# A change to a kernel

A Trainium2 kernel in raw Bass. Each change is traced through the code before it is run; then its result is given, and at the end why.

## The inputs

From the reference program:

~~~python
kernel_name = 'mk_macaron_d1_jaxref_r8_f4b648'
~~~

The reference program's inputs, by name, type and shape:

~~~text
L0_attn_x: float32 [4, 1024, 128]
L0_attn_wq: float32 [128, 128]
L0_attn_wk: float32 [128, 128]
L0_attn_wv: float32 [128, 256]
L0_attn_wg: float32 [128, 256]
L0_attn_wo: float32 [256, 128]
L0_ffn_w_freq_real: float32 [128, 128]
L0_ffn_w_freq_imag: float32 [128, 128]
L0_ffn_bias: float32 [128]
~~~

## The kernel

This version passes the check below. Lines that stand in the diff are not repeated here, as marked.

~~~python
import numpy as np
import concourse.bass as bass
from concourse import mybir
from contextlib import ExitStack
BATCHES, SEQ, D = 4, 1024, 128
HEADS, KEY, VAL = 8, 16, 32
PAIRS = HEADS // 2
CHUNK = 128
CHUNKS = SEQ // CHUNK
TILES = BATCHES * CHUNKS
QK = 2 * HEADS * KEY
VW = HEADS * VAL
VA = VAL + 1
LN_EPS = 1e-5
RMS_EPS = 1e-5
STEP = BATCHES
DEPTH = 5
COS_M, SIN_M, NEG_SIN_M, COS_C, CENTRE, IDENT, CAUSAL, BLOCK, PARITY = (
    slice(0, 128), slice(128, 256), slice(256, 384), slice(384, 512), slice(512, 640),
    slice(640, 768), slice(768, 896), slice(896, 896 + HEADS * VA),
    slice(896 + HEADS * VA, 898 + HEADS * VA))
CONST_A = 512
CONST_W = 898 + HEADS * VA
W_RE, W_IM, W_QKVG, W_O, W_BIAS = (
    slice(0, 128), slice(128, 256), slice(256, 256 + QK + 2 * VW),
    slice(1024, 1280), slice(1280, 1408))
WEIGHT_W = 1408
WARM = 26
# ... lines 29 to 41 stand in the diff
            return ctx.enter_context(nc.semaphore(name))
        cst = sb("cst", [128, CONST_W])
        wts = sb("wts", [128, WEIGHT_W])
        rope_t = sb("rope_t", [128, CHUNKS, 2, QK])
        floor_t = sb("floor_t", [128, CHUNKS, HEADS])
# ... lines 47 to 53 stand in the diff
        neg_half = sb("neg_half", [128, HEADS])
        x_in_t = sb("x_in_t", [128, STEP, 2 * D])
        xb = sb("xb", [128, 2, D])
        x1 = sb("x1", [128, STEP, D])
        x2 = sb("x2", [128, 2, D])
        xb2 = sb("xb2", [128, 2, D])
        x1t = sb("x1t", [128, CHUNK])
        x2t = sb("x2t", [128, CHUNK])
        bn = [sb(f"bn{n}", [128, 6]) for n in range(3)]
        mv = [sb(f"mv{n}", [128, 2]) for n in range(3)]
        ve = [sb(f"ve{n}", [128, 2, 1]) for n in range(3)]
        rs = [sb(f"rs{n}", [128, 2, 1]) for n in range(3)]
        term = sb("term", [128, 2, 2, QK])
# ... lines 67 to 74 stand in the diff
        osq = sb("osq", [128, HEADS, VAL])
        ssq = sb("ssq", [128, HEADS])
        ms = sb("ms", [128, HEADS])
        den = sb("den", [128, HEADS])
        w8 = sb("w8", [128, HEADS])
        rstd = sb("rstd", [128, HEADS, 1])
        og = sb("og", [128, 2, HEADS, VAL])
# ... lines 82 to 95 stand in the diff
        s_wffn, s_fourier, s_warm = sem("ffn_weights_in"), sem("fourier_in"), sem("warm_ready")
        s_rope = sem("rope_in")
        s_x = [sem(f"x_in{n}") for n in range(STEP)]
        s_setup_pe, s_setup_act, s_setup_pool = sem("setup_pe"), sem("setup_act"), sem("setup_pool")
        s_setup_dve = sem("setup_dve")
        s_dve_held, s_pe_held = sem("dve_held"), sem("pe_held")
# ... lines 102 to 116 stand in the diff
        s_ve = [sem(f"var_eps{n}") for n in range(3)]
        s_rs = [sem(f"rstd_norm{n}") for n in range(3)]
        def ge(eng, s, value):
            if not isinstance(value, int) or value > 0:
                eng.wait_ge(s, value)
        def upto(t):
            return min(t + 1, TILES) if isinstance(t, int) else t + 1
        def run(eng, slot):
            for s in range(2 * STEP):
                slot(s // STEP, s % STEP, lambda lag: 0 <= s - lag < TILES)
            with eng.Fori(2, CHUNKS) as i:
                for u in range(STEP):
                    slot(i, u, lambda lag: True)
            for s in range(TILES, TILES + DEPTH):
                slot(s // STEP, s % STEP, lambda lag: 0 <= s - lag < TILES)
        def tiles(i, u):
            return [i * STEP + u - lag for lag in range(DEPTH + 1)]
        def chunk_of(i, n):
            return i + n // BATCHES
        block = ctx.enter_context(nc.Block())
        @block.sync
        def _(sp):
            sp.dma_start(cst[:, 0:CONST_A], consts[:, 0:CONST_A]).then_inc(s_fourier, 16)
            for n in range(STEP):
                sp.dma_start(x_in_t[:, n, :], xin[n, :, :]).then_inc(s_x[n], 16)
            sp.dma_start(rope_t[:, 0, :, :],
                         rope[0, :, :].rearrange("p (s n) -> p s n", s=2)).then_inc(s_rope, 16)
            sp.dma_start(floor_t[:, :, :], floor).then_inc(s_floor, 16)
            def slot(i, u, tables, loads, stores):
                _, a, _, _, _, e = tiles(i, u)
                if tables and u == 0:
                    c = chunk_of(i, 0)
                    sp.wait_ge(s_rope, c * 16 + 16)
                    sp.dma_start(rope_t[:, bass.ds(c + 1, 1), :, :],
                                 rope[bass.ds(c + 1, 1), :, :].rearrange("o p (s n) -> p o s n", s=2)
                                 ).then_inc(s_rope, 16)
                if loads:
                    sp.wait_ge(s_bn[0], a + 1)
                    sp.wait_ge(s_xb, a + 1)
                    sp.wait_ge(s_f1, a + 1)
                    at = (u - 1) % STEP
                    sp.dma_start(x_in_t[:, at, :],
                                 xin[bass.ds(a + STEP, 1), :, :].rearrange("o p n -> (o p) n")
                                 ).then_inc(s_x[at], 16)
                if stores:
                    par = (u - 5) % 2
                    sp.wait_ge(s_res, e + 1)
                    sp.dma_start(out[bass.ds(e, 1), :, :].rearrange("o p n -> (o p) n"),
                                 res[:, par, :]).then_inc(s_out[par], 16)
            for s in range(2 * STEP):
                slot(s // STEP, s % STEP, True, s >= 1, s >= DEPTH)
            with sp.Fori(2, CHUNKS - 1) as i:
                for u in range(STEP):
                    slot(i, u, True, True, True)
            for s in range(TILES - STEP, TILES + DEPTH):
                slot(s // STEP, s % STEP, False, s - 1 + STEP < TILES, True)
            for n in range(2):
                sp.wait_ge(s_out[n], 16 * (TILES // 2))
        @block.gpsimd
        def _(pool):
            nc.gpsimd.memset(neg_half[:], -0.5)
            nc.gpsimd.memset(state[:], 0.0)
            nc.gpsimd.memset(v_aug[:, :, :, VAL:VA], 1.0).then_inc(s_setup_pool, 1)
            pool.wait_ge(s_wts, 16)
            nc.gpsimd.tensor_scalar(half_bias[:], wts[:, W_BIAS], 0.5, None,
                                    ALU.mult).then_inc(s_setup_pool, 1)
            pool.wait_ge(s_setup_pool, 2)
            def root(n, t, par):
                pool.wait_ge(s_ve[n], t + 1)
                nc.gpsimd.tensor_tensor(rs[n][:, par, :], ve[n][:, par, :], neg_half[:, 0:1],
                                        ALU.pow).then_inc(s_rs[n], 1)
            def slot(i, u, on):
                p, a, b, c, d, e = tiles(i, u)
                if on(4):
                    ge(pool, s_y, d)
                    pool.wait_ge(s_w8, d + 1)
                    nc.gpsimd.tensor_tensor(rstd[:, :, 0], w8[:], neg_half[:],
                                            ALU.pow).then_inc(s_rstd, 1)
                if on(5):
                    par = (u - 5) % 2
                    ge(pool, s_res, e - 1)
                    root(2, e, par)
                    pool.wait_ge(s_x2, e + 1)
                    nc.gpsimd.tensor_tensor(xb2[:, par, :], x2[:, par, :], half_bias[:],
                                            ALU.add).then_inc(s_xb2, 1)
                if on(2):
                    par = (u - 2) % 2
                    pool.wait_ge(s_term, b + 1)
                    ge(pool, s_st_ps, b - 1)
                    nc.gpsimd.tensor_tensor(qk[:, par, :], term[:, par, 0, :],
                                            term[:, par, 1, :], ALU.add).then_inc(s_qk, 1)
                if on(0):
                    ge(pool, s_x1, p - 1)
                    root(0, p, u % 2)
                    pool.wait_ge(s_x[u % STEP], chunk_of(i, u) * 16 + 16)
                    nc.gpsimd.tensor_tensor(xb[:, u % 2, :], x_in_t[:, u % STEP, 0:D],
                                            half_bias[:], ALU.add).then_inc(s_xb, 1)
                if on(1):
                    ge(pool, s_sg, a - 1)
                    root(1, a, (u - 1) % 2)
                if on(3):
                    pool.wait_ge(s_dst, c + 1)
                    pool.wait_ge(s_o, c + 1)
                    bt = (u - 3) % BATCHES
                    nc.gpsimd.tensor_tensor(state[:, bt, :], state[:, bt, :], d_state[:],
                                            ALU.add).then_inc(s_st, 1)
            run(pool, slot)
        @block.scalar
        def _(act):
            act.dma_start(wts[:, 0:256], weights[:, 0:256]).then_inc(s_wffn, 16)
# ... lines 227 to 240 stand in the diff
                if on(2):
                    act.wait_ge(s_x1t_ps, b + 1)
# ... lines 243 to 251 stand in the diff
                    act.wait_ge(s_rs[1], b + 1)
                    ge(act, s_st_ps, b - 1)
                    nc.scalar.activation(v_aug[:, par, :, 0:VAL],
# ... lines 255 to 271 stand in the diff
                    nc.scalar.activation(osq[:], o_v[:, :, 0:VAL], ACT.Square)
                    nc.scalar.activation(ssq[:], o_v[:, :, VAL], ACT.Square,
                                         scale=RMS_EPS ** 0.5).then_inc(s_osq, 1)
                if on(2):
                    par = (u - 2) % 2
                    act.wait_ge(s_g_ps, b + 1)
                    ge(act, s_og, b - 1)
                    nc.scalar.activation(sg[:, par, :, :],
                                         ps_vg[:, VW:2 * VW].rearrange("p (h d) -> p h d", h=HEADS),
                                         ACT.Silu, scale=rs[1][:, par, :]).then_inc(s_sg, 1)
            run(act, slot)
        @block.vector
        def _(dve):
            nc.vector.memset(warm[:], 1.0).then_inc(s_warm, 1)
            nc.vector.memset(ps_s0[:], 0.0)
            nc.vector.memset(ps_s1[:], 0.0).then_inc(s_setup_dve, 1)
            def stats(n, src):
                nc.vector.bn_stats(bn[n][:], src).then_inc(s_bn[n], 1)
            def aggregate(n, t):
                dve.wait_ge(s_bn[n], t + 1)
                dve.sem_inc(s_dve_held, 1)
                nc.vector.bn_aggr(mv[n][:], bn[n][:]).then_inc(s_mv[n], 1)
            def add_eps(n, t, par):
                dve.wait_ge(s_mv[n], t + 1)
                nc.vector.tensor_scalar(ve[n][:, par, :], mv[n][:, 1:2], LN_EPS, None,
                                        ALU.add).then_inc(s_ve[n], 1)
            def masked(n, c):
                dve.wait_ge(s_sc[n], c + 1)
                nc.vector.tensor_tensor(
                    probs[n][:], ps_s[n][:].rearrange("p (h i) -> p h i", h=PAIRS),
                    cst[:, CAUSAL].rearrange("p (o i) -> p o i", o=1).to_broadcast([128, PAIRS, CHUNK]),
                    ALU.mult).then_inc(s_p[n], 1)
            def slot(i, u, on):
                p, a, b, c, d, e = tiles(i, u)
                if on(5):
                    aggregate(2, e)
                if on(0):
                    dve.wait_ge(s_x[u % STEP], chunk_of(i, u) * 16 + 16)
                    stats(0, x_in_t[:, u % STEP, 0:D])
                if on(5):
                    add_eps(2, e, (u - 5) % 2)
                if on(0):
                    aggregate(0, p)
                if on(2):
                    par, ch = (u - 2) % 2, chunk_of(i, u - 2)
                    if u == 2:
                        dve.wait_ge(s_rope, ch * 16 + 16)
# ... lines 319 to 325 stand in the diff
                                                   ALU.mult, ALU.mult)
                    nc.vector.scalar_tensor_tensor(
                        term[:, par, 1, :].rearrange("p (m two) -> p m two", two=2), swapped,
                        rs[1][:, par, :],
                        rope_t[:, bass.ds(ch, 1), 1, :].rearrange("p o (m two) -> p (o m) two", two=2),
                        ALU.mult, ALU.mult).then_inc(s_term, 1)
# ... lines 332 to 340 stand in the diff
                    add_eps(0, p, u % 2)
                if on(3):
                    if isinstance(c, int) and c == 0:
# ... lines 344 to 354 stand in the diff
                    dve.wait_ge(s_rstd, d + 1)
                    ge(dve, s_yt_ps, d)
                    nc.vector.tensor_tensor(y[:].rearrange("p (h d) -> p h d", h=HEADS),
                                            og[:, (u - 4) % 2, :, :],
                                            rstd[:].to_broadcast([128, HEADS, VAL]),
                                            ALU.mult).then_inc(s_y, 1)
                if on(5):
                    par = (u - 5) % 2
                    dve.wait_ge(s_f2, e + 1)
# ... lines 364 to 370 stand in the diff
                    add_eps(1, a, (u - 1) % 2)
                if on(3):
                    dve.wait_ge(s_o, c + 1)
                    dve.wait_ge(s_sg, c + 1)
                    nc.vector.tensor_tensor(og[:, (u - 3) % 2, :, :], o_v[:, :, 0:VAL],
                                            sg[:, (u - 3) % 2, :, :], ALU.mult).then_inc(s_og, 1)
                    dve.wait_ge(s_st_ps, c + 1)
                    ge(dve, s_st, c)
                    nc.vector.tensor_tensor(d_state[:], ps_s0[:, 0:HEADS * VA],
                                            cst[:, BLOCK], ALU.mult).then_inc(s_dst, 1)
                if on(4):
                    par = (u - 4) % 2
# ... lines 383 to 389 stand in the diff
                    nc.vector.tensor_reduce(ms[:], osq[:], AX.X, ALU.add).then_inc(s_ms, 1)
                    nc.vector.tensor_tensor(
                        den[:], ssq[:],
                        floor_t[:, bass.ds(chunk_of(i, u - 3), 1), :].rearrange("p o h -> p (o h)"),
                        ALU.max).then_inc(s_den, 1)
                if on(4):
                    dve.wait_ge(s_x2, d + 1)
                    stats(2, x2[:, (u - 4) % 2, :])
                if on(3):
                    dve.wait_ge(s_ms, c + 1)
                    dve.wait_ge(s_den, c + 1)
                    ge(dve, s_rstd, c)
                    nc.vector.scalar_tensor_tensor(w8[:], ms[:], 1.0 / VAL, den[:],
                                                   ALU.mult, ALU.add).then_inc(s_w8, 1)
            run(dve, slot)
        @block.tensor
        def _(pe):
# ... lines 407 to 424 stand in the diff
            def centred_projections():
                pe.wait_ge(s_wts, 16)
# ... lines 427 to 441 stand in the diff
                    pair, parity = n + 2 * (h // 2), h % 2
                    at = parity * PAIRS + pair
                    for i in range(0, CHUNK, 32):
                        last = mm(ps_o[i:i + 32, at * VA:(at + 1) * VA], probs[n][:, h, i:i + 32],
                                  v_aug[:, par, at, :], start=False, stop=(n == 1),
                                  skip_group_check=True)
                return last
            def slot(i, u, on):
# ... lines 450 to 521 stand in the diff
                if on(2):
                    pe.wait_ge(s_v, b + 1)
# ... lines 524 to 533 stand in the diff
            run(pe, slot)
def constants():
    f = np.float32
    n = np.arange(D)
    ang = 2.0 * np.pi * ((n[:, None] * n[None, :]) % D) / D
    heads = np.arange(HEADS)
    order = np.concatenate([heads[0::2], heads[1::2]])
    cst = np.zeros((128, CONST_W), f)
    cst[:, COS_M], cst[:, SIN_M], cst[:, NEG_SIN_M] = np.cos(ang), np.sin(ang), -np.sin(ang)
    cst[:, CENTRE] = np.eye(D) - 1.0 / D
    cst[:, COS_C] = np.cos(ang)
    cst[0, COS_C] = 0.0
    cst[:, IDENT] = np.eye(128)
    cst[:, CAUSAL] = n[:, None] <= n[None, :]
    cst[:, BLOCK] = (n[:, None] // KEY == order[None, :]).repeat(VA, 1)
    cst[:, PARITY] = (n[:, None] // KEY) % 2 == np.arange(2)[None, :]
    lin = np.linspace(0.0, 1.0, KEY // 2).astype(f)
    angle = np.repeat(f(1.0) / np.power(f(10000.0), lin), 2).astype(f)
    pos = np.arange(SEQ, dtype=f)
    turn = (pos[:, None] * angle[None, :]).astype(f).astype(np.float64)
    cos, sin = np.cos(turn), np.sin(turn) * np.where(np.arange(KEY) % 2, 1.0, -1.0)
    decay = np.log1p(-np.power(2.0, -5.0 - heads)).astype(f).astype(np.float64)
    grow = np.exp(pos.astype(np.float64)[:, None] * decay[None, :])
    rope = np.empty((SEQ, 2, 2, HEADS, KEY), np.float64)
    for n_, tab in enumerate((cos, sin)):
        rope[:, n_, 0] = tab[:, None, :] * grow[:, :, None]
        rope[:, n_, 1] = tab[:, None, :] / grow[:, :, None] * KEY ** -0.5
    rope = rope.reshape(CHUNKS, CHUNK, 2 * QK).astype(f)
    rows = np.cumsum(grow, axis=0)[:, order]
    floor = (rows * RMS_EPS).reshape(CHUNKS, CHUNK, HEADS).transpose(1, 0, 2)
    return cst, rope, np.ascontiguousarray(floor).astype(f)
def kernel(L0_attn_x, L0_attn_wq, L0_attn_wk, L0_attn_wv, L0_attn_wg, L0_attn_wo,
           L0_ffn_w_freq_real, L0_ffn_w_freq_imag, L0_ffn_bias):
    import concourse.bacc as bacc
    from concourse.bass_utils import run_bass_kernel_spmd
    def by_parity(w):
        return w.reshape(-1, PAIRS, 2, VAL).transpose(0, 2, 1, 3).reshape(-1, VW)
    x = np.asarray(L0_attn_x).reshape(BATCHES, CHUNKS, CHUNK, D).transpose(1, 0, 2, 3)
    x = x.reshape(TILES, CHUNK, D)
    xin = np.ascontiguousarray(np.concatenate([x, x.transpose(0, 2, 1)], axis=2))
    wo = by_parity(np.asarray(L0_attn_wo).T).T.reshape(2, 128, D).transpose(1, 0, 2).reshape(128, 2 * D)
    weights = np.ascontiguousarray(np.concatenate([
        np.asarray(L0_ffn_w_freq_real), np.asarray(L0_ffn_w_freq_imag),
        np.asarray(L0_attn_wq), np.asarray(L0_attn_wk),
        by_parity(np.asarray(L0_attn_wv)), by_parity(np.asarray(L0_attn_wg)), wo,
        np.repeat(np.asarray(L0_ffn_bias).reshape(1, D), 128, axis=0)], axis=1))
    cst, rope, floor = constants()
    nc = bacc.Bacc("TRN2", target_bir_lowering=False, num_devices=1)
    arrays = {"xin": xin, "weights": weights, "consts": cst, "rope": rope, "row_floor": floor}
    aps = [nc.dram_tensor(n, v.shape, mybir.dt.float32, kind="ExternalInput").ap()
           for n, v in arrays.items()]
    out = nc.dram_tensor("out", (TILES, CHUNK, D), mybir.dt.float32, kind="ExternalOutput").ap()
    macaron_kernel(nc, *aps, out)
    got = run_bass_kernel_spmd(nc, [arrays], core_ids=[0]).results[0]["out"]
    return got.reshape(CHUNKS, BATCHES, CHUNK, D).transpose(1, 0, 2, 3).reshape(BATCHES, SEQ, D)
~~~

## The check

Each version is built for the chip and then run in the instruction-level simulator with its race detector on. The run must end, and the outputs must be finite and agree with the reference within bounds. A version can fail by a data race, a semaphore race, a deadlock, NaN or inf, wrong values, a read of memory that it has not written, or a refusal by the build. The simulator fills memory that was never written with NaN and refuses most reads of bytes that still belong to an earlier tile.

## Change 1, to the kernel above

~~~diff
--- before.py
+++ after.py
@@ -29,13 +29,14 @@
 def macaron_kernel(nc: bass.Bass, xin: bass.AP, weights: bass.AP, consts: bass.AP,
                    rope: bass.AP, floor: bass.AP, out: bass.AP):
     fp32 = mybir.dt.float32
+    fp32r = mybir.dt.float32r
     ALU = mybir.AluOpType
     ACT = mybir.ActivationFunctionType
     AX = mybir.AxisListType
     ctx = ExitStack()
     with ctx:
-        def sb(name, shape):
-            return ctx.enter_context(nc.sbuf_tensor(name, shape, fp32))
+        def sb(name, shape, dtype=fp32):
+            return ctx.enter_context(nc.sbuf_tensor(name, shape, dtype))
         def bank(name):
             return ctx.enter_context(nc.psum_tensor(name, [128, 512], fp32))
         def sem(name):
@@ -47,7 +48,8 @@
         ident = cst[:, IDENT]
         a_t = sb("a_t", [128, 128])
         b_t = sb("b_t", [128, 128])
-        warm = ctx.enter_context(nc.sbuf_tensor("warm", [128, 512], mybir.dt.bfloat16))
+        warm = sb("warm", [128, 512], mybir.dt.bfloat16)
+        ident_r = sb("ident_r", [128, 128], fp32r)
         m_c = sb("m_c", [128, 128])
         w_c = sb("w_c", [128, QK + 2 * VW])
         half_bias = sb("half_bias", [128, 128])
@@ -67,8 +69,13 @@
         qk = sb("qk", [128, 2, QK])
         v_aug = sb("v_aug", [128, 2, HEADS, VA])
         sg = sb("sg", [128, 2, HEADS, VAL])
-        k_t = sb("k_t", [128, CHUNK])
-        q_pad = sb("q_pad", [128, 2, CHUNK])
+        q_t = sb("q_t", [128, CHUNK])
+        qk_hl = sb("qk_hl", [128, 2 * PAIRS + 1, 4, 32], fp32r)
+        hl_flat = qk_hl[:].rearrange("p n b f -> p (n b f)")
+        q_hl = hl_flat[:, 0:512].rearrange("p (n b f) -> p n b f", n=PAIRS, b=4)
+        k_hl = hl_flat[:, 544:1056].rearrange("p (n b f) -> p n b f", n=PAIRS, b=4)
+        k_st = sb("k_st", [128, PAIRS, CHUNK], fp32r)
+        q_st = sb("q_st", [128, PAIRS, 2, CHUNK], fp32r)
         probs = [sb(f"probs{n}", [128, PAIRS, CHUNK]) for n in range(2)]
         state = sb("state", [128, BATCHES, HEADS * VA])
         d_state = sb("d_state", [128, HEADS * VA])
@@ -82,14 +89,15 @@
         y = sb("y", [128, HEADS * VAL])
         y_t = sb("y_t", [128, 2, CHUNK])
         res = sb("res", [128, 2, D])
-        ps_qk = bank("ps_qk")
+        ps_f = bank("ps_f")
         ps_vg = bank("ps_vg")
         ps_s0 = bank("ps_s0")
         ps_s1 = bank("ps_s1")
         ps_o = bank("ps_o")
-        ps_t2 = bank("ps_t2")
-        ps_t1 = bank("ps_t1")
-        ps_f = bank("ps_f")
+        ps_k = bank("ps_k")
+        ps_q = bank("ps_q")
+        ps_t = bank("ps_t")
+        F_AT = slice(QK, QK + D)
         ps_s = [ps_s0, ps_s1]
         o_v = ps_o[:, 0:HEADS * VA].rearrange("p (h d) -> p h d", h=HEADS)
         s_wts, s_cst, s_floor = sem("wts_in"), sem("cst_in"), sem("floor_in")
@@ -102,15 +110,15 @@
         s_out = [sem(f"out_stored{n}") for n in range(2)]
         (s_f1, s_x1, s_xb, s_x1t_ps, s_x1t, s_qk_ps, s_v_ps, s_g_ps, s_term, s_qk, s_v, s_sg,
          s_qkt_ps, s_qkt, s_o, s_osq, s_ms, s_den, s_w8, s_rstd, s_og, s_y, s_yt_ps, s_yt,
-         s_wo, s_x2, s_xb2, s_x2t_ps, s_x2t, s_st_ps, s_dst, s_st, s_f2, s_res) = [sem(n) for n in (
+         s_wo, s_x2, s_xb2, s_x2t_ps, s_x2t, s_st_ps, s_dst, s_st, s_f2, s_res, s_hi, s_lo, s_kst_ps, s_qst_ps, s_st_qk) = [sem(n) for n in (
              "f1_done", "x1_ready", "xb_ready", "x1t_in_psum", "x1t_ready", "qk_in_psum",
              "v_in_psum", "g_in_psum", "rope_terms", "qk_ready", "v_ready", "silu_ready", "qkt_in_psum",
              "qkt_ready", "o_done", "o_squares", "o_mean_sq", "den_ready", "w8_ready",
              "rstd_ready", "gated", "y_ready", "yt_in_psum", "yt_ready", "wo_done",
              "x2_ready", "xb2_ready", "x2t_in_psum", "x2t_ready", "dstate_in_psum",
-             "dstate_masked", "state_ready", "f2_done", "res_ready")]
+             "dstate_masked", "state_ready", "f2_done", "res_ready", "qk_hi", "qk_lo",
+             "kstack_in_psum", "qstack_in_psum", "stacks_ready")]
         s_sc = [sem(f"scores_done{n}") for n in range(2)]
-        s_pair = [sem(f"pair_scored{n}") for n in range(2)]
         s_p = [sem(f"probs_ready{n}") for n in range(2)]
         s_bn = [sem(f"bn_stats{n}") for n in range(3)]
         s_mv = [sem(f"mean_var{n}") for n in range(3)]
@@ -227,14 +235,15 @@
             act.dma_start(wts[:, 256:], weights[:, 256:]).then_inc(s_wts, 16)
             act.dma_start(cst[:, CONST_A:], consts[:, CONST_A:]).then_inc(s_cst, 16)
             act.wait_ge(s_setup_pe, 1)
-            nc.scalar.copy(a_t[:], ps_qk[:, 0:128])
-            nc.scalar.copy(b_t[:], ps_qk[:, 128:256]).then_inc(s_setup_act, 1)
+            nc.scalar.copy(a_t[:], ps_f[:, 0:128])
+            nc.scalar.copy(b_t[:], ps_f[:, 128:256]).then_inc(s_setup_act, 1)
             act.wait_ge(s_setup_pe, 2)
-            nc.scalar.mul(m_c[:], ps_qk[:, 256:384], 0.5 / D).then_inc(s_setup_act, 1)
+            nc.scalar.mul(m_c[:], ps_f[:, 256:384], 0.5 / D).then_inc(s_setup_act, 1)
             act.wait_ge(s_cst, 16)
             act.wait_ge(s_setup_pe, 3)
             nc.scalar.copy(w_c[:, 0:512], ps_vg[:])
-            nc.scalar.copy(w_c[:, 512:768], ps_t2[:, 0:256]).then_inc(s_setup_act, 1)
+            nc.scalar.copy(w_c[:, 512:768], ps_k[:, 0:256])
+            nc.scalar.copy(ident_r[:], ident).then_inc(s_setup_act, 1)
             act.wait_ge(s_setup_pool, 2)
             def slot(i, u, on):
                 p, a, b, c, d, e = tiles(i, u)
@@ -243,9 +252,9 @@
                 if on(5):
                     act.wait_ge(s_x2t_ps, e + 1)
                 if on(2):
-                    nc.scalar.copy(x1t[:], ps_t1[:, 0:CHUNK]).then_inc(s_x1t, 1)
-                if on(5):
-                    nc.scalar.copy(x2t[:], ps_t1[:, CHUNK:2 * CHUNK]).then_inc(s_x2t, 1)
+                    nc.scalar.copy(x1t[:], ps_t[:, 0:CHUNK]).then_inc(s_x1t, 1)
+                if on(5):
+                    nc.scalar.copy(x2t[:], ps_t[:, CHUNK:2 * CHUNK]).then_inc(s_x2t, 1)
                 if on(2):
                     par = (u - 2) % 2
                     act.wait_ge(s_v_ps, b + 1)
@@ -255,17 +264,28 @@
                                          ps_vg[:, 0:VW].rearrange("p (h d) -> p h d", h=HEADS),
                                          ACT.Copy, scale=rs[1][:, par, :]).then_inc(s_v, 1)
                 if on(2):
+                    act.wait_ge(s_qk, b + 1)
+                    ge(act, s_qst_ps, b)
+                    nc.scalar.copy(qk_hl[:, 0:2 * PAIRS, 1:3, :],
+                                   qk[:, (u - 2) % 2, :].rearrange("p (n o f) -> p n o f", o=1, f=32)
+                                   .to_broadcast([128, 2 * PAIRS, 2, 32])).then_inc(s_hi, 1)
+                if on(2):
                     act.wait_ge(s_qkt_ps, b + 1)
                 if on(4):
                     act.wait_ge(s_yt_ps, d + 1)
                 if on(4):
-                    nc.scalar.copy(y_t[:], ps_t2[:, 2 * CHUNK:].rearrange("p (n c) -> p n c", n=2)
+                    nc.scalar.copy(y_t[:], ps_t[:, 2 * CHUNK:].rearrange("p (n c) -> p n c", n=2)
                                    ).then_inc(s_yt, 1)
                 if on(2):
+                    nc.scalar.copy(q_t[:], ps_t[:, 0:CHUNK]).then_inc(s_qkt, 1)
+                    act.wait_ge(s_kst_ps, b + 1)
+                    nc.scalar.copy(k_st[:], ps_k[:].rearrange("p (n c) -> p n c", n=PAIRS))
+                    act.wait_ge(s_qst_ps, b + 1)
                     for n in range(2):
-                        nc.scalar.activation(q_pad[:, n, :], ps_t2[:, 0:CHUNK], ACT.Copy,
-                                             scale=cst[:, PARITY.start + n:PARITY.start + n + 1])
-                    nc.scalar.copy(k_t[:], ps_t2[:, CHUNK:2 * CHUNK]).then_inc(s_qkt, 1)
+                        last = nc.scalar.activation(
+                            q_st[:, :, n, :], ps_q[:].rearrange("p (n c) -> p n c", n=PAIRS),
+                            ACT.Copy, scale=cst[:, PARITY.start + n:PARITY.start + n + 1])
+                    last.then_inc(s_st_qk, 1)
                 if on(3):
                     act.wait_ge(s_og, c + 1)
                     ge(act, s_w8, c)
@@ -319,7 +339,7 @@
                     dve.wait_ge(s_qk_ps, b + 1)
                     dve.wait_ge(s_rs[1], b + 1)
                     ge(dve, s_qk, b - 1)
-                    src = ps_qk[:, 0:QK]
+                    src = ps_f[:, 0:QK]
                     swapped = src.rearrange("p (m two) -> p m two", two=2)[:, :, ::-1]
                     nc.vector.scalar_tensor_tensor(term[:, par, 0, :], src, rs[1][:, par, :],
                                                    rope_t[:, bass.ds(ch, 1), 0, :],
@@ -332,9 +352,11 @@
                 if on(1):
                     par = (u - 1) % 2
                     dve.wait_ge(s_f1, a + 1)
+                    if on(2):
+                        dve.wait_ge(s_qk_ps, b + 1)
                     dve.wait_ge(s_rs[0], a + 1)
                     dve.wait_ge(s_xb, a + 1)
-                    nc.vector.scalar_tensor_tensor(x1[:, (u - 1) % STEP, :], ps_f[:, 0:D],
+                    nc.vector.scalar_tensor_tensor(x1[:, (u - 1) % STEP, :], ps_f[:, F_AT],
                                                    rs[0][:, par, :], xb[:, par, :],
                                                    ALU.mult, ALU.add).then_inc(s_x1, 1)
                 if on(0):
@@ -344,11 +366,20 @@
                         dve.wait_ge(s_cst, 16)
                         dve.wait_ge(s_floor, 16)
                     masked(0, c)
+                if on(3):
+                    masked(1, c)
+                if on(2):
+                    dve.wait_ge(s_hi, b + 1)
+                    whole = [qk[:, (u - 2) % 2, n * 128:(n + 1) * 128]
+                             .rearrange("p (n o f) -> p n o f", o=1, f=32)
+                             .to_broadcast([128, PAIRS, 2, 32]) for n in range(2)]
+                    nc.vector.tensor_tensor(k_hl[:, :, 2:4, :], whole[1], k_hl[:, :, 0:2, :],
+                                            ALU.subtract)
+                    nc.vector.tensor_tensor(q_hl[:, :, 0:4:3, :], whole[0], q_hl[:, :, 1:3, :],
+                                            ALU.subtract).then_inc(s_lo, 1)
                 if on(1):
                     dve.wait_ge(s_x1, a + 1)
                     stats(1, x1[:, (u - 1) % STEP, :])
-                if on(3):
-                    masked(1, c)
                 if on(1):
                     aggregate(1, a)
                 if on(4):
@@ -364,7 +395,7 @@
                     dve.wait_ge(s_rs[2], e + 1)
                     dve.wait_ge(s_xb2, e + 1)
                     ge(dve, s_out[par], 16 * (i * (STEP // 2) + (u - 5) // 2))
-                    nc.vector.scalar_tensor_tensor(res[:, par, :], ps_f[:, 0:D],
+                    nc.vector.scalar_tensor_tensor(res[:, par, :], ps_f[:, F_AT],
                                                    rs[2][:, par, :], xb2[:, par, :],
                                                    ALU.mult, ALU.add).then_inc(s_res, 1)
                 if on(1):
@@ -383,7 +414,7 @@
                     dve.wait_ge(s_wo, d + 1)
                     ge(dve, s_x2t_ps, d - 1)
                     ge(dve, s_xb2, d - 1)
-                    nc.vector.tensor_tensor(x2[:, par, :], ps_f[:, 0:D],
+                    nc.vector.tensor_tensor(x2[:, par, :], ps_f[:, F_AT],
                                             x1[:, (u - 4) % STEP, :], ALU.add).then_inc(s_x2, 1)
                 if on(3):
                     dve.wait_ge(s_osq, c + 1)
@@ -407,18 +438,18 @@
             mm = nc.tensor.matmul
             pe.wait_ge(s_warm, 1)
             for _ in range(WARM):
-                mm(ps_t1[:], warm[:, 0:128], warm[:], start=True, stop=True)
+                mm(ps_t[:], warm[:, 0:128], warm[:], start=True, stop=True)
             pe.wait_ge(s_fourier, 16)
             pe.wait_ge(s_wffn, 16)
             w_re, w_im = wts[:, W_RE], wts[:, W_IM]
             cos_m, sin_m, neg_sin, cos_c = (cst[:, n] for n in (COS_M, SIN_M, NEG_SIN_M, COS_C))
-            mm(ps_qk[:, 0:128], w_re, cos_c, start=True, stop=False)
-            mm(ps_qk[:, 0:128], w_im, sin_m, start=False, stop=True)
-            mm(ps_qk[:, 128:256], w_im, cos_c, start=True, stop=False)
-            mm(ps_qk[:, 128:256], w_re, neg_sin, start=False, stop=True).then_inc(s_setup_pe, 1)
+            mm(ps_f[:, 0:128], w_re, cos_c, start=True, stop=False)
+            mm(ps_f[:, 0:128], w_im, sin_m, start=False, stop=True)
+            mm(ps_f[:, 128:256], w_im, cos_c, start=True, stop=False)
+            mm(ps_f[:, 128:256], w_re, neg_sin, start=False, stop=True).then_inc(s_setup_pe, 1)
             pe.wait_ge(s_setup_act, 1)
-            mm(ps_qk[:, 256:384], a_t[:], cos_m, start=True, stop=False)
-            mm(ps_qk[:, 256:384], b_t[:], neg_sin, start=False, stop=True).then_inc(s_setup_pe, 1)
+            mm(ps_f[:, 256:384], a_t[:], cos_m, start=True, stop=False)
+            mm(ps_f[:, 256:384], b_t[:], neg_sin, start=False, stop=True).then_inc(s_setup_pe, 1)
             pe.wait_ge(s_setup_act, 2)
             pe.wait_ge(s_setup_dve, 1)
             pe.wait_ge(s_setup_pool, 2)
@@ -427,15 +458,19 @@
                 pe.wait_ge(s_cst, 16)
                 mm(ps_vg[:], cst[:, CENTRE], wts[:, W_QKVG.start:W_QKVG.start + 512],
                    start=True, stop=True)
-                mm(ps_t2[:, 0:256], cst[:, CENTRE], wts[:, W_QKVG.start + 512:W_QKVG.stop],
+                mm(ps_k[:, 0:256], cst[:, CENTRE], wts[:, W_QKVG.start + 512:W_QKVG.stop],
                    start=True, stop=True).then_inc(s_setup_pe, 1)
                 pe.wait_ge(s_setup_act, 3)
-            def scores(pair):
-                ps = ps_s[pair % 2][:].rearrange("p (h i) -> p h i", h=PAIRS)
-                rows, at = slice(32 * pair, 32 * pair + 32), 2 * (pair // 2)
-                for j in range(0, CHUNK, 32):
-                    last = mm(ps[j:j + 32, at:at + 2, j:CHUNK], k_t[rows, j:j + 32],
-                              q_pad[rows, :, j:CHUNK], start=True, stop=True)
+            def scores(n):
+                for pair in (n, n + 2):
+                    last = mm(ps_s[n][:, pair // 2 * 2 * CHUNK:(pair // 2 + 1) * 2 * CHUNK],
+                              k_st[:, pair, :], q_st[:, pair, :, :], start=True, stop=True)
+                last.then_inc(s_sc[n], 1)
+            def stack(ps, src):
+                for pair in range(PAIRS):
+                    last = mm(ps[:, pair * CHUNK:(pair + 1) * CHUNK],
+                              src[:, pair, :, :].rearrange("p b f -> p (b f)"), ident_r[:],
+                              start=True, stop=True)
                 return last
             def weigh(n, par):
                 for h in range(PAIRS):
@@ -450,72 +485,68 @@
                 p, a, b, c, d, e = tiles(i, u)
                 if isinstance(b, int) and b == 0:
                     centred_projections()
-                if on(3):
-                    pe.wait_ge(s_qkt, c + 1)
+                if on(2):
+                    ge(pe, s_yt, upto(d - 1))
+                    ge(pe, s_qkt, upto(b - 1))
+                    pe.wait_ge(s_x1, b + 1)
+                    nc.tensor.transpose(ps_t[:, 0:CHUNK], x1[:, (u - 2) % STEP, :],
+                                        ident).then_inc(s_x1t_ps, 1)
+                if on(5):
+                    pe.wait_ge(s_x2, e + 1)
+                    ge(pe, s_yt, upto(d - 1))
+                    ge(pe, s_qkt, upto(b - 1))
+                    nc.tensor.transpose(ps_t[:, CHUNK:2 * CHUNK], x2[:, (u - 5) % 2, :],
+                                        ident).then_inc(s_x2t_ps, 1)
+                if on(3):
+                    pe.wait_ge(s_st_qk, c + 1)
                     ge(pe, s_dst, c)
-                    pe.sem_inc(s_pe_held, 1)
-                    scores(0).then_inc(s_pair[0], 1)
-                if on(2):
-                    ge(pe, s_x2t, e)
-                    pe.wait_ge(s_x1, b + 1)
-                    nc.tensor.transpose(ps_t1[:, 0:CHUNK], x1[:, (u - 2) % STEP, :],
-                                        ident).then_inc(s_x1t_ps, 1)
-                if on(5):
-                    pe.wait_ge(s_x2, e + 1)
-                    ge(pe, s_x2t, e)
-                    nc.tensor.transpose(ps_t1[:, CHUNK:2 * CHUNK], x2[:, (u - 5) % 2, :],
-                                        ident).then_inc(s_x2t_ps, 1)
-                if on(3):
+                    scores(0)
                     ge(pe, s_p[1], c)
-                    pe.sem_inc(s_pe_held, 1)
-                    scores(1).then_inc(s_pair[1], 1)
-                if on(2):
-                    pe.wait_ge(s_x1t, b + 1)
-                    ge(pe, s_term, b)
-                    mm(ps_qk[:, 0:QK], x1t[:], w_c[:, 0:QK], start=True, stop=True).then_inc(s_qk_ps, 1)
+                    scores(1)
                 if on(1):
                     ge(pe, s_x2, upto(e))
                     pe.wait_ge(s_x[(u - 1) % STEP], chunk_of(i, u - 1) * 16 + 16)
-                    mm(ps_f[:, 0:D], x_in_t[:, (u - 1) % STEP, D:2 * D], m_c[:],
+                    mm(ps_f[:, F_AT], x_in_t[:, (u - 1) % STEP, D:2 * D], m_c[:],
                        start=True, stop=True).then_inc(s_f1, 1)
-                if on(3):
-                    for n in range(2):
-                        pe.wait_ge(s_pair[n], c + 1)
-                        pe.sem_inc(s_pe_held, 1)
-                        scores(2 + n).then_inc(s_sc[n], 1)
+                if on(2):
+                    pe.wait_ge(s_x1t, b + 1)
+                    ge(pe, s_x2, upto(e))
+                    mm(ps_f[:, 0:QK], x1t[:], w_c[:, 0:QK], start=True, stop=True).then_inc(s_qk_ps, 1)
                 if on(2):
                     ge(pe, s_sg, b)
                     mm(ps_vg[:, 0:VW], x1t[:], w_c[:, QK:QK + VW], start=True, stop=True).then_inc(s_v_ps, 1)
-                if on(5):
-                    pe.wait_ge(s_x2t, e + 1)
-                    ge(pe, s_x1, upto(a))
-                    mm(ps_f[:, 0:D], x2t[:], m_c[:], start=True, stop=True).then_inc(s_f2, 1)
                 if on(3):
                     ge(pe, s_osq, c)
                     ge(pe, s_st, c - 1)
-                    bt = (u - 3) % BATCHES
-                    half = PAIRS * VA
-                    for n in range(2):
-                        mm(ps_o[:, n * half:(n + 1) * half], q_pad[:, n, :],
-                           state[:, bt, n * half:(n + 1) * half], start=(n == 0), stop=False,
-                           skip_group_check=True)
+                    mm(ps_o[:, 0:HEADS * VA], q_t[:], state[:, (u - 3) % BATCHES, :],
+                       start=True, stop=False, skip_group_check=True)
                     pe.wait_ge(s_v, c + 1)
                     for n in range(2):
                         pe.wait_ge(s_p[n], c + 1)
                         last = weigh(n, (u - 3) % 2)
                     last.then_inc(s_o, 1)
+                if on(5):
+                    pe.wait_ge(s_x2t, e + 1)
+                    ge(pe, s_term, upto(b))
+                    ge(pe, s_x1, upto(a))
+                    mm(ps_f[:, F_AT], x2t[:], m_c[:], start=True, stop=True).then_inc(s_f2, 1)
+                if on(4):
+                    pe.wait_ge(s_y, d + 1)
+                    ge(pe, s_x1t, upto(b))
+                    ge(pe, s_x2t, upto(e))
+                    nc.tensor.transpose(ps_t[:, 2 * CHUNK:3 * CHUNK], y[:, 0:128], ident)
+                    nc.tensor.transpose(ps_t[:, 3 * CHUNK:4 * CHUNK], y[:, 128:256],
+                                        ident).then_inc(s_yt_ps, 1)
                 if on(2):
                     pe.wait_ge(s_qk, b + 1)
-                    ge(pe, s_yt, upto(d - 1))
-                    nc.tensor.transpose(ps_t2[:, 0:CHUNK], qk[:, (u - 2) % 2, 0:128], ident)
-                    nc.tensor.transpose(ps_t2[:, CHUNK:2 * CHUNK], qk[:, (u - 2) % 2, 128:256],
+                    ge(pe, s_x1t, upto(b))
+                    ge(pe, s_x2t, upto(e))
+                    nc.tensor.transpose(ps_t[:, 0:CHUNK], qk[:, (u - 2) % 2, 0:128],
                                         ident).then_inc(s_qkt_ps, 1)
-                if on(4):
-                    pe.wait_ge(s_y, d + 1)
-                    ge(pe, s_qkt, upto(b - 1))
-                    nc.tensor.transpose(ps_t2[:, 2 * CHUNK:3 * CHUNK], y[:, 0:128], ident)
-                    nc.tensor.transpose(ps_t2[:, 3 * CHUNK:4 * CHUNK], y[:, 128:256],
-                                        ident).then_inc(s_yt_ps, 1)
+                    pe.wait_ge(s_lo, b + 1)
+                    ge(pe, s_st_qk, b)
+                    stack(ps_k, k_hl).then_inc(s_kst_ps, 1)
+                    stack(ps_q, q_hl).then_inc(s_qst_ps, 1)
                 if on(3):
                     mm(ps_s0[:, 0:HEADS * VA], qk[:, (u - 3) % 2, 128:256], v_aug[:, (u - 3) % 2, :, :],
                        start=True, stop=True).then_inc(s_st_ps, 1)
@@ -524,10 +555,11 @@
                     mm(ps_vg[:, VW:], x1t[:], w_c[:, QK + VW:], start=True, stop=True).then_inc(s_g_ps, 1)
                 if on(4):
                     pe.wait_ge(s_yt, d + 1)
+                    ge(pe, s_term, upto(b))
                     ge(pe, s_x1, upto(a))
                     ge(pe, s_res, upto(e))
                     for n in range(2):
-                        last = mm(ps_f[:, 0:D], y_t[:, n, :],
+                        last = mm(ps_f[:, F_AT], y_t[:, n, :],
                                   wts[:, W_O.start + n * 128:W_O.start + (n + 1) * 128],
                                   start=(n == 0), stop=(n == 1))
                     last.then_inc(s_wo, 1)
~~~

### Trace

1. Hunks in order.
- Helpers: `fp32r` is added, and `sb` takes a dtype.
- Buffers: `ident_r`, `q_t`, `qk_hl` (with views `q_hl`, `k_hl`), `k_st` and `q_st` replace `k_t` and `q_pad`.
- Banks: `ps_qk` goes. `ps_f` holds QK in columns 0:256 and F in 256:384. `ps_t1` and `ps_t2` become `ps_t`; `ps_k` and `ps_q` are new.
- Semaphores: `s_hi`, `s_lo`, `s_kst_ps`, `s_qst_ps` and `s_st_qk` are added; `s_pair` goes.
- ScalarE: setup moves banks and writes `ident_r`; a hi copy and the stack copies are added.
- VectorE: `x1` gains a wait, `masked(1)` moves earlier, and two subtractions are added.
- TensorE: whole-bank scores and `stack` are added, and the slot order and waits change.

2. Layout of `qk_hl`, 9*4*32 = 1152 elements. The hi copy writes `qk_hl[:, 0:2 * PAIRS, 1:3, :]`, flat n*128+32 to n*128+96. For n = 0..3 that is `q_hl` blocks 1 and 2. For n = 4 it is 544..608, which is `k_hl[:, 0, 0:2]`; for n = 7 it is 928..992, and 544+3*128 = 928, so `k_hl[:, 3, 0:2]`. The subtractions fill `k_hl` blocks 2 and 3 and `q_hl` blocks 0 and 3 (`0:4:3` has two members). Is any byte read unwritten? `stack` reads 0..512 and 544..1056, all covered; 512..544 and the tail are never read.

3. Arithmetic. K rows are [hi, hi, lo, lo], q rows [lo, hi, hi, lo], so the 128-row contraction gives all four products, (hi+lo)(hi+lo). `stack` computes src.T @ I, so partition = b*32+f. PARITY is (p//16)%2, which equals (f//16)%2, so the same mask still separates the pair's two heads. `scores(n)` puts pair n in columns 0:256 and pair n+2 in 256:512; `weigh` reads h with `pair = n + 2 * (h // 2)`, `parity = h % 2`. These agree. The upper triangle is now really computed, but `masked` multiplies by CAUSAL, and within one chunk the decay ratio is at most about e^4, so it stays finite.

4. State term: `mm(ps_o[:, 0:HEADS * VA], q_t[:], state[...])` has no parity mask. `d_state` is multiplied by BLOCK and `state` starts at zero, so rows of other heads are zero; the mask was redundant. `start=True` clears the bank's bits before `weigh` accumulates with `start=False`, and nothing else writes `ps_o`.

5. Operand legality. The hi copy has three free dimensions per side, with a step of 0 in its input. The second subtraction's output steps are 128, 96 and 1, also three, within the three 3-D patterns the Trainium skill gives for tensor_tensor. All inputs start at partition 0, so no quadrant differs. Each matmul with fp32r operands has both in fp32r: `k_hl`/`q_hl` with `ident_r`, `k_st` with `q_st`. Their writers are engine instructions with fp32r outputs, so values are rounded on write. The outputs are 256 and 128 columns of fp32, inside one bank. A 2-D output with a 3-D moving operand also occurs in the `ps_s0` matmul with `v_aug`. ScalarE reads PSUM and writes SBUF, which is allowed.

6. Setup. `ident_r` is written after `act.wait_ge(s_cst, 16)` and before the third `s_setup_act`, which TensorE waits for in `centred_projections` at b = 0. The `ps_k` read into `w_c` precedes that same increment, so `stack(ps_k, ...)` is safe at tile 0. The counts remain 1, 2, 3.

7. `ps_f`: can TensorE write while VectorE reads the other columns? The Trainium skill's PSUM page makes that a collision per bank and quadrant. Slot order on TensorE is f1(a), qk(b), f2(e), wo(d); on VectorE term(b), x1(a), res(e), x2(d).
- Slot 1: f1(0), then x1(0) reads.
- Slot 2: the x2 wait is empty (e = -3), but the earlier `pe.wait_ge(s_x1, b + 1)` demands x1(0). x1(1) waits `s_qk_ps` for 1, so qk(0) has finished writing.
- Slot 3: term(0) must be over before f1(2). `pe.wait_ge(s_st_qk, c + 1)` = 1 stands earlier and descends from term(0) through `s_qk`. That closes the absence of the old `ge(pe, s_term, b)`.
- Slot 10: f1(9) waits x2(5), the last reader of slot 9. f2(5) waits term 9 and x1 10; wo(6) adds res 6.
- Slot 36: f2(31) follows x2(31) through `s_x2` at 32; `upto` caps term and x1 at 32.

Every reader–writer pair is ordered.

8. `ps_t`: x1t and x2t transposes wait `s_yt upto(d-1)` and `s_qkt upto(b-1)`, the last two ScalarE reads of the bank in the previous slot. In slot 10 that is yt 6 and qkt 8. ScalarE waits both `s_x1t_ps` and `s_x2t_ps` before reading either. The y and q transposes wait both `s_x1t` and `s_x2t`, and ScalarE again waits both counters before `y_t` and `q_t`. In slot 34, b = 32: `s_qkt upto(31)` is 32, attainable.

9. `ps_k`, `ps_q`, `k_st`, `q_st`. ScalarE overwrites `k_st` after `s_kst_ps` b+1, which TensorE raises after scores(c) in the same slot; the Trainium skill says matmuls complete in program order. The next stack waits `ge(pe, s_st_qk, b)`, raised by the last of the three ScalarE copies; that queue is strict FIFO per the skill. `q_t` for tile c is covered by `s_qkt` and `s_st_qk`; its overwrite waits `s_qkt_ps` b+1, issued after the read.

10. `qk_hl` and `qk` reuse. The hi copy waits `s_qst_ps` at b, so both stacks of b-1 have read. GpSimd rewrites a `qk` half for tile b after `s_st_ps` b-1; that matmul for tile b-2 follows `s_lo` for it on TensorE, and `s_lo` follows `s_hi`. Both extra readers are covered.

11. Score banks. `scores(0)` waits `s_dst` c, the read of `ps_s0` for c-1, and `scores(1)` waits `s_p[1]` c. The state matmul into `ps_s0` follows `s_p[0]` c+1 in `weigh`. Dropping `s_pair` strands no wait; its two increments and the loop that waited on it are gone.

12. Does VectorE's new wait on `s_hi` form a cycle? Slot 10: TensorE transposes, scores, f1, qk, v. VectorE does term(8); GpSimd adds `qk`, its earlier waits including those on x2(5), `ve[2]` and w8, which VectorE supplies before term or in slot 9. ScalarE does x1t, v (rs1 from slot 9), then hi. VectorE then passes masked(0), masked(1) and lo. Only afterwards come y, `s_yt_ps`, the q transpose, the stacks, res and og. No producer of hi waits on lo or a later result, so the suspicion fails. In slot 2, c and d parts are off and the same chain holds; slots 34 to 36 have no lo.

13. Forecast. The riskiest access is VectorE reading one half of `ps_f` beside TensorE writes to the other; the `s_qk_ps` wait before `x1` and the term, x1, res and x2 waits on TensorE close it. What remains is the fp32r rounding and the builder's fp32r rules, where the code is consistently typed. The version should pass.

Verdict before the run: it passes the check (chance of passing: 83 in 100).

### Result

The version passed the check.

## Why change 1 passed

A near version failed with a data race:

~~~text
PsumBankConflict: PSUM bank conflict (core 0): DVE READ(ps_f) and the earlier PE WRITE(ps_f) both use PSUM bank 0, partitions 0-31, and nothing orders them: the earlier instruction is PE instruction #38 and engine DVE is only synchronized with PE instructions through #37.
Prior Instruction I-1756 :  PE Matmult wait:S[x_in1]>=16 out=[dt.float32@ps_f_set+256:[[512, 128], [1, 128]]] in=[dt.float32@m_c_set:[[128, 128], [1, 128]], dt.float32@x_in_t_set+384:[[1024, 128], [1, 128]]] start_tensor_calc=True stop_tensor_calc=True tile_size=(128, 128) tile_position=(0, 0)  update:S[f1_done]++1
[cut]
~~~

From that version to this one:

~~~diff
--- before.py
+++ after.py
@@ -353,4 +353,6 @@
                     par = (u - 1) % 2
                     dve.wait_ge(s_f1, a + 1)
+                    if on(2):
+                        dve.wait_ge(s_qk_ps, b + 1)
                     dve.wait_ge(s_rs[0], a + 1)
                     dve.wait_ge(s_xb, a + 1)
@@ -502,8 +504,4 @@
                     ge(pe, s_p[1], c)
                     scores(1)
-                if on(2):
-                    pe.wait_ge(s_x1t, b + 1)
-                    ge(pe, s_x2, upto(e))
-                    mm(ps_f[:, 0:QK], x1t[:], w_c[:, 0:QK], start=True, stop=True).then_inc(s_qk_ps, 1)
                 if on(1):
                     ge(pe, s_x2, upto(e))
@@ -511,4 +509,8 @@
                     mm(ps_f[:, F_AT], x_in_t[:, (u - 1) % STEP, D:2 * D], m_c[:],
                        start=True, stop=True).then_inc(s_f1, 1)
+                if on(2):
+                    pe.wait_ge(s_x1t, b + 1)
+                    ge(pe, s_x2, upto(e))
+                    mm(ps_f[:, 0:QK], x1t[:], w_c[:, 0:QK], start=True, stop=True).then_inc(s_qk_ps, 1)
                 if on(2):
                     ge(pe, s_sg, b)
~~~

`ps_f` now holds QK in columns 0:256 and `F_AT` in 256:384, so disjoint columns share one bank. The PSUM skill page states the deciding rule, and the message enforces it: a PE write and a VectorE read in one bank and quadrant must be ordered, whatever the columns.

The weakest place is a slot with both matmuls, first slot 2 (a = 1, b = 0). The near version issued the QK matmul first. VectorE's rope terms read `ps_f` after `dve.wait_ge(s_qk_ps, b + 1)`, while the later `F_AT` matmul could still write. The message shows that matmul: `ps_f_set+256`, `m_c_set`, `S[x_in1]>=16`, PE #38, with VectorE synchronized only through #37, likely the QK matmul. The reader is likely the rope term of tile 0, since the `x1` read waits on `s_f1`.

In this version `F_AT` is issued before QK. The PSUM skill page says matmuls complete in program order, so `s_qk_ps` covers both writes. The reverse pair, the `x1` read against the QK write, is covered by the wait added before `x1`; the rope terms' own `s_qk_ps` wait, earlier on the same queue, already demands it. The next slot's first `F_AT` write comes after waits on `s_st_qk`, which descends from `s_term`, and on `s_x1`; the later `F_AT` matmuls of a slot, f2 and wo, wait on `s_term` and `s_x1` directly.

On a chip. No chip run of this version is shown, and a pass in the simulator leaves that open.

The trace in hindsight. The forecast was right. Step 7 decided it: it set out the `ps_f` order on both engines and closed the next-slot writes and the `x1` read. It left unpaired the access that the near version broke, the rope term of tile b against the `F_AT` write of tile a in the same slot. The order it lists, f1 then qk, closes that pair, but the step only asserts "Every reader–writer pair is ordered". Step 13 repeats the gap as a false claim: the waits it names do not close that pair, which is closed by the issue order together with the rope terms' own `s_qk_ps` wait. Step 3 names the wrong triangle for this layout: score rows are keys and columns are queries, `CAUSAL` keeps row <= column, and the old code already computed that upper part, so what is newly computed and masked lies below the diagonal; its conclusion is unaffected. Step 5's "values are rounded on write" rested on a guess. The pass settles the build's acceptance of the fp32r operands and the accuracy in the simulator.

To carry over. When two matmul outputs are packed into one PSUM bank and quadrant, check each reader against the other column range's write in the same slot: what it waits on must cover the last matmul issued into that bank and quadrant before the read, as that matmul's own semaphore, a later matmul's, or one that descends from either does.
